# A change to a kernel

A Trainium2 kernel in Tile. Each change is traced through the code before it is run; then its result is given, and at the end why.

## The inputs

From the reference program:

~~~python
kernel_name = 'mk_adj_ffn_d2_adj_256_031f82'
~~~

The reference program's inputs, by name, type and shape:

~~~text
x: float32 [32, 512, 256]
adj: int32 [32, 512, 512]
L0_gnn_W: float32 [4, 256, 64]
L0_gnn_a_src: float32 [4, 5, 64]
L0_gnn_a_dst: float32 [4, 5, 64]
L0_gnn_bias: float32 [4, 64]
L0_gnn_ln_gamma: float32 [4, 64]
L0_gnn_ln_beta: float32 [4, 64]
L0_ffn_W_in: float32 [256, 1160]
L0_ffn_conv_w: float32 [640, 4]
L0_ffn_conv_b: float32 [640]
L0_ffn_dt_bias: float32 [8]
L0_ffn_A_log: float32 [8]
L0_ffn_D: float32 [8]
L0_ffn_norm_w: float32 [512]
L0_ffn_W_out: float32 [512, 256]
L0_ffn_W_lin: float32 [256, 256]
L0_ffn_b_lin: float32 [256]
L1_gnn_W: float32 [256, 256]
L1_gnn_a: float32 [512]
L1_ffn_W_ih: float32 [1024, 256]
L1_ffn_W_hh: float32 [1024, 256]
L1_ffn_b_ih: float32 [1024]
L1_ffn_b_hh: float32 [1024]
L1_ffn_W_lin: float32 [2, 256]
L1_ffn_b_lin: float32 [2]
L1_ffn_fw_att: float32 [1, 256]
L1_ffn_bw_att: float32 [1, 256]
~~~

## The kernel

This version passes the check below. Parts that the changes do not touch are left out, as marked.

~~~python
import itertools
from contextlib import ExitStack
import concourse.bass as bass
import concourse.tile as tile
from concourse import mybir
from concourse.masks import make_identity
from concourse._compat import with_exitstack
F32 = mybir.dt.float32
I32 = mybir.dt.int32
BF16 = mybir.dt.bfloat16
U8 = mybir.dt.uint8
AF = mybir.ActivationFunctionType
ALU = mybir.AluOpType
AX = mybir.AxisListType
PSUM = bass.MemoryType.PSUM
DRAM = bass.MemoryType.DRAM
P = 128
N = 512
NT = N // P
D = 256
DK = D // P
H0, HO, T0 = 4, 64, 5
DI, DS, NH, HD = 512, 64, 8, 64
NC = DI // P
DIN = 2 * DI + 2 * DS + NH
# ... lines 26 to 32 stand in the diff
CH = 16
class Consts:
    pass
def setup_consts(nc, const):
    c = Consts()
    c.ident = const.tile([P, P], F32, name="ident")
    make_identity(nc, c.ident)
# ... lines 40 to 42 left out
def rstd_of(nc, small, c, var, n, eps, scale=1.0):
    ve = small.tile([P, n], F32, tag=f"ve{n}", name="ve")
    nc.gpsimd.tensor_scalar(ve, var, scale, eps, ALU.mult, ALU.add)
    rs = small.tile([P, n], F32, tag=f"rs{n}", name="rs")
    nc.gpsimd.tensor_tensor(rs, ve, c.mhalf[:, :n], ALU.pow)
    return rs
def layernorm(nc, small, c, dst, src, n):
    st = small.tile([P, n, 6], F32, tag=f"bnst{n}", name="bnst")
    mv = small.tile([P, n, 2], F32, tag=f"bnmv{n}", name="bnmv")
# ... lines 52 to 54 left out
    rs = rstd_of(nc, small, c, mv[:, :, 1], n, LN_EPS)
    for i in range(n):
        nc.vector.tensor_scalar(
            dst[:, i, :], src[:, i, :], mv[:, i, 0:1], rs[:, i : i + 1], ALU.subtract, ALU.mult
        )
def layers_per_batch(ctx, tc, c, a, X3, odd=None):
    nc = tc.nc
# ... lines 62 to 69 stand in the diff
        t = (pool or wp).tile([P, src.shape[0] // P, cols], F32, name=name)
        nc.sync.dma_start(out=t, in_=src.rearrange("(k p) c -> p k c", p=P))
        return t
    def load_row(src, name):
        t = wp.tile([P, src.shape[1]], F32, name=name)
        nc.sync.dma_start(out=t, in_=src.to_broadcast([P, src.shape[1]]))
        return t
    tri = wp.tile([P, P], F32, name="tri")
    late = wp.tile([P, P], F32, name="late")
    ones = wp.tile([P, P], F32, name="ones")
    nc.gpsimd.memset(ones, 1.0)
    nc.gpsimd.affine_select(
# ... lines 82 to 107 stand in the diff
    wset = setup.enter_context(tc.tile_pool(name="wset", bufs=1))
    w0 = load_k(a.w0, D, "w0")
    w0t = load_k(a.w0t, D, "w0t", wset)
    asrc = load_k(a.asrc, T0, "asrc", wset)
    adst = load_k(a.adst, T0, "adst", wset)
    bias0 = load_row(a.bias0, "bias0")
    gamma = load_row(a.gamma, "gamma")
    beta = load_row(a.beta, "beta")
# ... lines 116 to 122 stand in the diff
    woutt = load_k(a.woutt, DI, "woutt", wset)
    wlin = load_k(a.wlin, D, "wlin", wset)
    blin = load_row(a.blin, "blin")
    w1 = load_k(a.w1, D, "w1")
    w1t = load_k(a.w1t, D, "w1t", wset)
    a1 = load_k(a.a1, 2, "a1", wset)
    def score_weights0(vec, half, name):
        pw = bank(name)
        for k in range(DK):
            for j in range(H0 // 2):
                r0 = half * HO
                n = (k * (H0 // 2) + j) * T0
                nc.tensor.matmul(
                    pw[:, n : n + T0],
                    w0t[r0 : r0 + HO, j, k * P : (k + 1) * P],
                    vec[r0 : r0 + HO, j, :],
                    start=True, stop=True,
                )
        return pw[:, : DK * (H0 // 2) * T0].rearrange("p (k j t) -> p k j t", k=DK, t=T0)
# ... lines 142 to 165 left out
    else:
        sw0 = wp.tile([P, DK, 32 + 4 * H0], F32, name="sw0")
        sw1 = wp.tile([P, DK, 32 + 4], F32, name="sw1")
# ... lines 169 to 182 left out
        for k in range(DK):
            pw = score_weights1(k)
            for to, n, f in ((2, 0, 0.8), (35, 0, 0.8), (0, 1, 0.8), (1, 1, 0.2), (32, 1, 0.8), (33, 1, 0.2), (34, 1, 0.8)):
                nc.vector.tensor_scalar(sw1[:, k, to : to + 1], pw[:, n : n + 1], f, None, ALU.mult)
        sgn0 = wp.tile([3 * H0, 1], F32, name="sgn0")
        nc.vector.memset(sgn0, 1.0)
        nc.vector.memset(sgn0[: 2 * H0], -1.0)
        sgn1 = wp.tile([3, 1], F32, name="sgn1")
        nc.vector.memset(sgn1, 1.0)
        nc.vector.memset(sgn1[:2], -1.0)
        neg1 = wp.tile([P, 1], F32, name="neg1")
        nc.vector.memset(neg1, -1.0)
        neghalf = wp.tile([P, 1], F32, name="neghalf")
        nc.vector.memset(neghalf, -0.5)
        sall = wp.tile([P, nb, H0 + 1, NT], F32, name="sall")
        chk = wp.tile([P, nb], F32, name="chk")
        mall0 = wp.tile([4 * H0, nb], F32, name="mall0")
# ... lines 200 to 205 stand in the diff
    nc.vector.tensor_scalar(convb, convb, 0.5, None, ALU.mult)
    aneg = wp.tile([P, NH], F32, name="aneg")
    nc.scalar.activation(aneg, alog, AF.Exp)
    nc.vector.tensor_scalar(aneg, aneg, -1.0, None, ALU.mult)
    wc = wp.tile([P, NC, D], F32, name="wc")
    for cc in range(NC):
        pw = bank(f"pwc{cc}")
        for k in range(DK):
            nc.tensor.matmul(
                pw[:, :D], woutt[:, k, cc * P : (cc + 1) * P], wlin[:, k, :],
                start=(k == 0), stop=(k == DK - 1),
            )
        nc.vector.tensor_scalar(wc[:, cc, :], pw[:, :D], normw[:, cc, :], None, ALU.mult)
    setup.close()
# ... lines 220 to 225 stand in the diff
            pt = bank(f"p{name}_{k}", pool)
            for i in range(NT):
                nc.tensor.transpose(
                    pt[:, i * P : (i + 1) * P], src[:, i, k * P : (k + 1) * P], c.ident
                )
            nc.scalar.copy(dst[:, k, :], pt)
        return dst
    def project(dst, xT, w, name, pool):
        for j in range(NT // 2):
            pp = bank(f"p{name}_{j}", pool)
            for i in range(2):
                it = 2 * j + i
                for k in range(DK):
                    nc.tensor.matmul(
                        pp[:, i * D : (i + 1) * D], xT[:, k, it * P : (it + 1) * P], w[:, k, :],
                        start=(k == 0), stop=(k == DK - 1),
                    )
            nc.scalar.copy(dst[:, 2 * j : 2 * j + 2, :].rearrange("p i d -> p (i d)"), pp)
    def scores(w, msk, pbc, bias, pool, name):
        for it in range(NT):
# ... lines 246 to 248 left out
    def softmax_T(w, wT, slope, sums, pool, name):
        mx = small.tile([P, NT], F32, tag=f"mx{slope}", name=f"mx{name}")
        for it in range(NT):
# ... lines 252 to 259 left out
        for it in range(NT):
# ... lines 261 to 264 left out
            pt = bank(f"pT{name}_{it}", pool)
# ... lines 266 to 272 left out
    def after0(b, state, x, o, hn):
        of = o.rearrange("p i d -> p (i d)")
# ... lines 275 to 277 left out
        G = NT * H0
        og = o.rearrange("p i (h e) -> p (i h) e", h=H0)
        mean = small.tile([P, G], F32, tag="mean", name=f"mean{b}")
        nc.vector.tensor_reduce(mean, og, AX.X, ALU.add)
        nc.vector.tensor_scalar(mean, mean, 1.0 / HO, None, ALU.mult)
        nc.vector.tensor_tensor(og, og, mean.unsqueeze(2).to_broadcast([P, G, HO]), ALU.subtract)
        yield
        sq = two.tile([P, NT, D], F32, tag="rowa", name=f"sq{b}")
        nc.scalar.activation(sq, o, AF.Square)
        vs = small.tile([P, G], F32, tag="vs", name=f"vs{b}")
        nc.vector.tensor_reduce(vs, sq.rearrange("p i (h e) -> p (i h) e", h=H0), AX.X, ALU.add)
        rs = rstd_of(nc, small, c, vs, G, 1e-6, scale=1.0 / HO)
        nc.vector.tensor_tensor(og, og, rs.unsqueeze(2).to_broadcast([P, G, HO]), ALU.mult)
        nc.gpsimd.tensor_tensor(o, o, gamma.unsqueeze(1).to_broadcast([P, NT, D]), ALU.mult)
        nc.gpsimd.tensor_tensor(x, x, o, ALU.add)
        state["x"] = x
        yield
# ... lines 295 to 301 stand in the diff
        nc.gpsimd.tensor_tensor(x, x, beta.unsqueeze(1).to_broadcast([P, NT, D]), ALU.add)
# ... lines 303 to 309 stand in the diff
        hn = one.tile([P, NT, D], F32, tag="hn", name=f"hn{b}")
        project(hn, xT, w0, f"hn{b}", psa)
        yield
        ed = one.tile([P, N], F32, tag="ed", name=f"ed{b}")
        esn = one.tile([P, NT, H0 * T0], F32, tag="esn", name=f"esn{b}")
        ped = bank(f"ped{b}", psa)
        for k in range(DK):
            nc.tensor.matmul(ped, wad[:, k, :], xT[:, k, :], start=(k == 0), stop=(k == DK - 1))
        nc.scalar.copy(ed, ped)
        pes = bank(f"pes{b}", psa)
        for it in range(NT):
            for k in range(DK):
                nc.tensor.matmul(
                    pes[:, it * P : (it + 1) * P], xT[:, k, it * P : (it + 1) * P], was[:, k, :],
                    start=(k == 0), stop=(k == DK - 1),
                )
        nc.scalar.copy(esn, pes.rearrange("p (i r) -> p i r", i=NT)[:, :, : H0 * T0])
        yield
        sums = small.tile([P, H0, NT], F32, tag="sums", name=f"sums{b}")
        avT = two.tile([P, 2, N], F32, tag="rowa", name=f"avT{b}")
        for h in range(H0):
# ... lines 331 to 343 left out
            pa = bank(f"pav{b}_{h}", psa)
# ... lines 345 to 351 left out
        rinv = small.tile([P, NT, H0], F32, tag="rinv", name=f"rinv{b}")
        nc.vector.reciprocal(rinv, sums.rearrange("p h i -> p i h"))
        o = two.tile([P, NT, D], F32, tag="rowa", name=f"o{b}")
        for j in range(NT // 2):
            pt = bank(f"pavT{b}_{j}", psa)
            for i in range(2):
                it = 2 * j + i
                for hp in range(2):
                    nc.tensor.transpose(
                        pt[:, i * D + hp * P : i * D + (hp + 1) * P],
                        avT[:, hp, it * P : (it + 1) * P], c.ident,
                    )
            nc.vector.tensor_tensor(
                o[:, 2 * j : 2 * j + 2, :].rearrange("p i (h e) -> p (i h) e", h=H0),
                pt.rearrange("p (i e) -> p i e", e=HO),
                rinv[:, 2 * j : 2 * j + 2, :].rearrange("p i h -> p (i h)").unsqueeze(2).to_broadcast([P, 2 * H0, HO]),
                ALU.mult,
            )
        nc.gpsimd.tensor_tensor(o, o, bias0.unsqueeze(1).to_broadcast([P, NT, D]), ALU.add)
        yield
        state["msk1"] = msk1
        yield from after0(b, state, x, o, hn)
    def exponents(gT, sw, sgn, most, n, tag, name):
        pr = bank(f"pr{name}", psa)
        for k in range(DK):
            nc.tensor.matmul(pr[: 32 + 4 * n], sw[:, k, :], gT[:, k, :], start=(k == 0), stop=(k == DK - 1))
        nc.vector.tensor_reduce(most, pr[32 : 32 + 4 * n], AX.X, ALU.max)
        mx = small.tile([3 * n, 1], F32, tag=f"mx{tag}", name=f"mx{name}")
# ... lines 380 to 385 stand in the diff
                pc[:, j * 2 * n : (j + 1) * 2 * n], rows[: 2 * n, j * P : (j + 1) * P], c.ident[: 2 * n, : 2 * n]
# ... lines 387 to 421 stand in the diff
                nc.tensor.matmul(
                    pm[:, i * P : (i + 1) * P], msk[:, i, j * P : (j + 1) * P], identb, start=True, stop=True
                )
            nc.scalar.copy(adjT[:, j, :], pm)
# ... lines 426 to 432 stand in the diff
                it = 2 * j + i
                for k in range(DK):
                    nc.tensor.matmul(
                        pp[:, i * D : (i + 1) * D], xT[:, k, it * P : (it + 1) * P], w0[:, k, :],
                        start=(k == 0), stop=(k == DK - 1),
                    )
            nc.scalar.copy(hn[:, 2 * j : 2 * j + 2, :].rearrange("p i d -> p (i d)"), pp)
# ... lines 440 to 471 stand in the diff
        yield
        state["adjT"] = adjT
# ... lines 474 to 497 stand in the diff
        nc.scalar.activation(ee, ee, AF.Exp)
        u = small.tile([P, NT, NH], F32, tag="u", name=f"u{b}")
        nc.vector.tensor_scalar(u, ee, 2.0, None, ALU.add)
        nc.vector.reciprocal(u, u)
        nc.vector.tensor_tensor(u, u, ee, ALU.mult)
        u2 = small.tile([P, NT, NH], F32, tag="u2", name=f"u2{b}")
        nc.vector.tensor_tensor(u2, u, u, ALU.mult)
        q = small.tile([P, NT, NH], F32, tag="q", name=f"q{b}")
        nc.vector.tensor_scalar(q, u2, 2.0 / 17, None, ALU.mult)
        for m in (15, 13, 11, 9, 7, 5, 3):
            nc.vector.scalar_tensor_tensor(q, q, 2.0 / m, u2, ALU.add, ALU.mult)
# ... lines 509 to 544 stand in the diff
                nc.tensor.matmul(
                    pz, win[:, k, col : col + P], mT[:, k, :], start=(k == 0), stop=(k == DK - 1)
                )
            return pz
        zs = two.tile([P, NC, N], F32, tag="wide", bufs=4 if odd is not None else 3, name=f"zs{b}")
        for cc in range(NC):
            pz = channels(cc * P, f"pz{b}_{cc}")
            th = two.tile([P, N], F32, tag="th", name=f"thz{b}_{cc}")
            nc.scalar.activation(th, pz, AF.Tanh)
            nc.vector.scalar_tensor_tensor(zs[:, cc, :], th, 1.0, pz, ALU.add, ALU.mult)
            yield
        xh = two.tile([P, NC, N], F32, tag="wide", bufs=4 if odd is not None else 3, name=f"xh{b}")
        bT = one.tile([DS, N], F32, tag="bT", name=f"bT{b}")
        cT = one.tile([P, N], F32, tag="cT", name=f"cT{b}")
        for cc in range(NC + 1):
            pz = channels(DI + cc * P, f"px{b}_{cc}")
            acc = two.tile([P, N], F32, tag="acc", name=f"acc{b}_{cc}")
# ... lines 562 to 577 left out
        xdt = two.tile([P, NT, DI], F32, tag="wide", bufs=4 if odd is not None else 3, name=f"xdt{b}")
        for s in range(NT):
            px = bank(f"pxd{b}_{s}")
            for cc in range(NC):
                nc.tensor.transpose(
                    px[:, cc * P : (cc + 1) * P], xh[:, cc, s * P : (s + 1) * P], c.ident
                )
            nc.vector.tensor_tensor(
                xdt[:, s, :].rearrange("p (h e) -> p h e", h=NH),
                px.rearrange("p (h e) -> p h e", h=NH),
                dt[:, s, :].unsqueeze(2).to_broadcast([P, NH, HD]),
                ALU.mult,
            )
        yield
        pbn = bank(f"pbn{b}")
        for i in range(NT - 1):
            nc.tensor.transpose(pbn[:, i * DS : (i + 1) * DS], bT[:, i * P : (i + 1) * P], c.ident[:DS, :DS])
        bn = one.tile([P, NT - 1, 2, DS], F32, tag="bn", name=f"bn{b}")
# ... lines 596 to 633 stand in the diff
            nc.tensor.matmul(
# ... lines 635 to 696 stand in the diff
            nc.tensor.matmul(pss[32 * cc : 32 * (cc + 1), :], ones[:, :32], zs[:, cc, :], start=True, stop=True)
        ssr = one.tile([P, N], F32, tag="ssr", name=f"ssr{b}")
        nc.scalar.copy(ssr, pss)
        pst = bank(f"psc{b}")
        for i in range(NT):
            nc.tensor.matmul(pst[:, i : i + 1], ssr[:, i * P : (i + 1) * P], quart, start=True, stop=True)
        ssc = small.tile([P, NT], F32, tag="ssc", name=f"ssc{b}")
        nc.vector.tensor_copy(ssc, pst[:, :NT])
        rr = rstd_of(nc, small, c, ssc, NT, 1e-5, scale=1.0 / DI)
        yield
        for i in range(NT):
            po = bank(f"po{b}_{i}")
            for cc in range(NC):
                nc.tensor.matmul(
                    po[:, :D], xh[:, cc, i * P : (i + 1) * P], wc[:, cc, :],
                    start=(cc == 0), stop=(cc == NC - 1),
# ... lines 713 to 718 left out
        em = two.tile([P, NT, D], F32, tag="rowa", name=f"em{b}")
# ... lines 720 to 726 left out
    def attention1(b, state):
        x, msk1 = state["x"], state["msk1"]
        xg = two.tile([P, NT, D], F32, tag="rowa", name=f"xg{b}")
        layernorm(nc, small, c, xg, x, NT)
        yield
        gT = transposed(xg, "xT", f"gT{b}", psa)
# ... lines 733 to 736 left out
        for it in range(NT):
# ... lines 738 to 755 left out
        yield from softmax_T(w, qT, 0.2, sum1, psa, f"v{b}")
        rinv1 = small.tile([P, NT], F32, tag="rinv1", name=f"rinv1_{b}")
        nc.vector.reciprocal(rinv1, sum1)
        v = two.tile([P, NT, D], F32, tag="rowa", name=f"ov{b}")
        for it in range(NT):
            po = bank(f"pov{b}_{it}")
            for j in range(NT):
                nc.tensor.matmul(
                    po[:, :D], qT[:, j, it * P : (it + 1) * P], wh[:, j, :],
                    start=(j == 0), stop=(j == NT - 1),
                )
            nc.vector.tensor_scalar(v[:, it, :], po[:, :D], rinv1[:, it : it + 1], None, ALU.mult)
        yield
        yield from after1(b, x, v)
    def plain1(b, state):
        x, adjT = state["x"], state["adjT"]
        xg = two.tile([P, NT, D], F32, tag="rowa", name=f"xg{b}")
        layernorm(nc, small, c, xg, x, NT)
# ... lines 774 to 782 stand in the diff
                it = 2 * j + i
                for k in range(DK):
                    nc.tensor.matmul(
                        pp[:, i * D : (i + 1) * D], gT[:, k, it * P : (it + 1) * P], w1[:, k, :],
                        start=(k == 0), stop=(k == DK - 1),
                    )
            nc.vector.tensor_tensor(
                wb[:, 2 * j : 2 * j + 2, :D], pp.rearrange("p (i d) -> p i d", i=2),
                cols[:, 2 * j : 2 * j + 2, 1:2].to_broadcast([P, 2, D]), ALU.mult,
# ... lines 792 to 805 stand in the diff
            nc.vector.tensor_scalar(sums, po[:, D : D + 1], TINY, None, ALU.max)
            rinv = small.tile([P, 1], F32, tag="rinv1", name=f"rinv1_{b}_{it}")
            nc.vector.reciprocal(rinv, sums)
            nc.vector.tensor_scalar(v[:, it, :], po[:, :D], rinv, None, ALU.mult)
# ... lines 810 to 832 stand in the diff
        nc.vector.tensor_scalar(good, rf, 2.0 * TINY, None, ALU.is_ge)
        nc.vector.scalar_tensor_tensor(good, rf, HUGE, good, ALU.is_le, ALU.mult)
        fine = wp.tile([P, 2], F32, name="fine")
        nc.vector.memset(fine, 1.0)
        nc.vector.tensor_reduce(fine[:, 0:1], good, AX.X, ALU.min)
        nc.vector.tensor_scalar(chk, chk, 0.25 * NT * N, None, ALU.is_equal)
        nc.vector.tensor_reduce(fine[:, 1:2], chk, AX.X, ALU.min)
        nc.vector.tensor_tensor(fine[:, 0:1], fine[:, 0:1], fine[:, 1:2], ALU.mult)
        for most, n in ((mall0, H0), (mall1, 1)):
            pair = wp.tile([4 * n, n], F32, name=f"pair{n}")
            nc.vector.tensor_tensor(pair, c.ident[: 4 * n, 2 * n : 3 * n], c.ident[: 4 * n, 3 * n : 4 * n], ALU.add)
            pf = bank(f"pmost{n}")
            nc.tensor.matmul(pf[:nb, :n], most, pair, start=True, stop=True)
            low = wp.tile([nb, n], F32, name=f"low{n}")
            nc.vector.tensor_scalar(low, pf[:nb, :n], EXP_MAX, None, ALU.is_le)
            nc.vector.tensor_reduce(fine[:nb, 1:2], low, AX.X, ALU.min)
# ... lines 849 to 852 left out
def recurrence(ctx, tc, c, a, X3, out):
    nc = tc.nc
    T = X3.shape[0]
    Q, J = 4, 64
    WA, WB = 3 * J, J + 2
    W = WA + WB
    wp = ctx.enter_context(tc.tile_pool(name="rw", bufs=1))
    xp_ = ctx.enter_context(tc.tile_pool(name="rx", bufs=2))
    st = ctx.enter_context(tc.tile_pool(name="rs", bufs=3))
    ch = ctx.enter_context(tc.tile_pool(name="rc", bufs=2))
    small = ctx.enter_context(tc.tile_pool(name="rsm", bufs=2))
    psg = ctx.enter_context(tc.tile_pool(name="psg", bufs=3, space=PSUM))
    psx = ctx.enter_context(tc.tile_pool(name="psx", bufs=2, space=PSUM))
# ... lines 866 to 911 left out
    one = wp.tile([P, GB], F32, name="one")
# ... lines 913 to 926 left out
    NX = CH // 4
    def normalised(t0, out_):
# ... lines 929 to 945 left out
        def turn(n):
            pt = psx.tile([P, DK, P], F32, tag="px", name=f"pxt{t0}_{n}")
            for k in range(DK):
                nc.tensor.transpose(pt[:, k, :], xs[n][:, k * P : (k + 1) * P], c.ident)
            xT = xp_.tile([P, DK, P], F32, tag=f"xT{n}", name=f"xTr{t0}_{n}")
# ... lines 951 to 953 left out
    def results(t0, hh, gh, pp):
# ... lines 955 to 960 left out
        todo = []
        n = CH // 2
        for s in (slice(0, n), slice(n, CH)):
            r = R[:, t0 + s.start : t0 + s.stop, :]
            pf = pp[:, s.start : s.stop, :]
            pb = pp[:, s.start + 1 : s.stop + 1, :]
            m = gh[:, s, :]
            bc = [P, n, J]
# ... lines 969 to 983 left out
        for (s, e, _), p in zip(PARTS, pg):
# ... lines 985 to 988 left out
        for (s, e, _), p in zip(PARTS, pg):
# ... lines 990 to 1002 left out
    with tc.manual_schedule(engines={mybir.EngineType.PE, mybir.EngineType.DVE, mybir.EngineType.Activation}):
        xT = [None] * NX
# ... lines 1005 to 1014 left out
        pp = ch.tile([P, CH + 1, J], F32, tag="pp", name="pp0")
        nc.vector.memset(pp[:, 0, :], 0.0)
        h = hh = gh = None
        for t in range(T + 1):
            s = t % CH
            last = t == T
            if s == 0 and not last:
# ... lines 1022 to 1025 left out
                if t:
                    xT, nxt = nxt, [None] * NX
                    pp = ch.tile([P, CH + 1, J], F32, tag="pp", name=f"pp{t0}")
# ... lines 1029 to 1089 left out
def kernel_body(ctx: ExitStack, tc: tile.TileContext, a, out):
    nc = tc.nc
    nb = a.x.shape[0]
    const = ctx.enter_context(tc.tile_pool(name="const", bufs=1))
# ... lines 1094 to 1096 left out
    odd = const.tile([1, 1], I32, name="odd")
# ... lines 1098 to 1164 left out
~~~

## The check

Each version is built for the chip and then run in the instruction-level simulator with its race detector on. The run must end, and the outputs must be finite and agree with the reference within bounds. A version can fail by a data race, a semaphore race, a deadlock, NaN or inf, wrong values, a read of memory that it has not written, or a refusal by the build. The simulator fills memory that was never written with NaN and refuses most reads of bytes that still belong to an earlier tile. Tile gives a tile its slot at its first write; tiles of one tag take their slots in the order in which the code first writes them, while other ready work may be reordered; a deadlock over slots is found when the kernel is built.

## Change 1, to the kernel above

~~~diff
--- before.py
+++ after.py
@@ -26,7 +26,6 @@
 NEG = -1.0e9
 LN_EPS = 1e-5
 MIN_F32 = -3.0e38
-LOW = -1.0e30
 TINY, HUGE = 1.0e-25, 1.0e37
 EXP_MAX = 80.0
 GB = 32
@@ -62,8 +61,8 @@
     nb = a.x.shape[0]
     wp = ctx.enter_context(tc.tile_pool(name="wp", bufs=1))
     small = ctx.enter_context(tc.tile_pool(name="small", bufs=3))
-    psa = ctx.enter_context(tc.tile_pool(name="psa", bufs=3, space=PSUM))
-    psr = ctx.enter_context(tc.tile_pool(name="psr", bufs=5, space=PSUM))
+    psa = ctx.enter_context(tc.tile_pool(name="psa", bufs=4, space=PSUM))
+    psr = ctx.enter_context(tc.tile_pool(name="psr", bufs=4, space=PSUM))
     def bank(name, pool=psr):
         return pool.tile([P, 512], F32, tag="bank", name=name)
     def load_k(src, cols, name, pool=None):
@@ -82,26 +81,10 @@
         tri, ones, pattern=[[1, P]], base=0, channel_multiplier=-1, compare_op=ALU.is_ge, fill=0.0,
     )
     nc.vector.tensor_tensor(late, ones, tri, ALU.subtract)
-    masked = wp.tile([P, P], BF16, name="masked")
-    nc.vector.tensor_scalar(masked, late, LOW, None, ALU.mult)
     identb = wp.tile([P, P], BF16, name="identb")
     nc.vector.tensor_copy(identb, c.ident)
     lane = wp.tile([P, 32], F32, name="lane")
     nc.vector.tensor_reduce(lane, c.ident.rearrange("p (i k) -> p k i", k=32), AX.X, ALU.add)
-    low = wp.tile([P, 1], F32, name="low")
-    high = wp.tile([P, 1], F32, name="high")
-    nhigh = wp.tile([P, 1], F32, name="nhigh")
-    nc.vector.tensor_reduce(low, lane[:, :NH], AX.X, ALU.add)
-    nc.vector.tensor_reduce(high, lane[:, NH : 2 * NH], AX.X, ALU.add)
-    nc.vector.tensor_scalar(nhigh, high, -1.0, None, ALU.mult)
-    ofhead = wp.tile([P, NH], F32, name="ofhead")
-    nc.vector.tensor_tensor(ofhead, lane[:, :NH], lane[:, NH : 2 * NH], ALU.add)
-    ofpair = wp.tile([P, NC], F32, name="ofpair")
-    nc.vector.tensor_reduce(ofpair, lane[:, :NH].rearrange("p (c two) -> p c two", two=2), AX.X, ALU.add)
-    odd_ = wp.tile([P, 2], F32, name="odd_")
-    nc.vector.tensor_reduce(odd_, lane[:, :NH].rearrange("p (c two) -> p two c", two=2), AX.X, ALU.add)
-    halves = wp.tile([P, 2, DS], F32, name="halves")
-    nc.vector.tensor_copy(halves, odd_.unsqueeze(2).to_broadcast([P, 2, DS]))
     quart = wp.tile([P, 1], F32, name="quart")
     nc.vector.tensor_copy(quart, lane[:, 0:1])
     setup = ExitStack()
@@ -116,7 +99,8 @@
     win = load_k(a.win, DIN, "win")
     convw = load_k(a.convw, 4, "convw")
     convb = load_k(a.convb, 1, "convb")
-    dtb = load_row(a.dtb, "dtb")
+    dtb = wp.tile([NH, 1], F32, name="dtb")
+    nc.sync.dma_start(out=dtb, in_=a.dtb.rearrange("o h -> h o"))
     alog = load_row(a.alog, "alog")
     dcol = load_k(a.dcol, 1, "dcol")
     normw = load_k(a.normw, 1, "normw", wset)
@@ -200,6 +184,8 @@
         mall1 = wp.tile([4, nb], F32, name="mall1")
     da = wp.tile([P, NT, 32], F32, name="da")
     nc.gpsimd.memset(da, 0.0)
+    came = wp.tile([P, NT - 1, NC, 2, HD], F32, name="came")
+    nc.gpsimd.memset(came, 0.0)
     for k in range(DK):
         nc.vector.tensor_scalar(win[:, k, 0:DI], win[:, k, 0:DI], 0.5, None, ALU.mult)
     nc.vector.tensor_scalar(convw, convw, 0.5, None, ALU.mult)
@@ -220,6 +206,7 @@
     io = ctx.enter_context(tc.tile_pool(name="io", bufs=2))
     one = ctx.enter_context(tc.tile_pool(name="one", bufs=1))
     two = ctx.enter_context(tc.tile_pool(name="two", bufs=2))
+    way = ctx.enter_context(tc.tile_pool(name="way", bufs=2, space=DRAM))
     def transposed(src, tag, name, pool):
         dst = one.tile([P, DK, N], F32, tag=tag, name=name)
         for k in range(DK):
@@ -295,7 +282,7 @@
     def attention0(b, state):
         adj = io.tile([P, NT, N], I32, tag="adj", bufs=1, name=f"adj{b}")
         nc.sync.dma_start(out=adj, in_=a.adj[b].rearrange("(i p) j -> p i j", p=P))
-        x = io.tile([P, NT, D], F32, tag="x", bufs=3, name=f"x{b}")
+        x = io.tile([P, NT, D], F32, tag="x", bufs=4, name=f"x{b}")
         nc.sync.dma_start(out=x, in_=a.x[b].rearrange("(i p) d -> p i d", p=P))
         xn = two.tile([P, NT, D], F32, tag="rowa", name=f"xn{b}")
         layernorm(nc, small, c, xn, x, NT)
@@ -303,7 +290,7 @@
         msk = one.tile([P, T0 + 1, NT, N], U8, tag="msk", name=f"msk{b}")
         for t in range(T0 + 1):
             nc.vector.tensor_scalar(msk[:, t], adj, float(t), None, ALU.is_equal)
-        msk1 = two.tile([P, NT, N], U8, tag="msk1", bufs=3, name=f"msk1_{b}")
+        msk1 = two.tile([P, NT, N], U8, tag="msk1", bufs=4, name=f"msk1_{b}")
         nc.vector.tensor_scalar(msk1, adj, 0.0, None, ALU.is_gt)
         yield
         xT = transposed(xn, "xT", f"xT{b}", psa)
@@ -380,6 +367,8 @@
         nc.vector.tensor_tensor(mx, most[: 3 * n], sgn, ALU.mult)
         rows = one.tile([3 * n, N], F32, tag=f"rows{tag}", name=f"rows{name}")
         nc.scalar.activation(rows, pr[: 3 * n], AF.Exp, bias=mx)
+        line = way.tile([1, n * N], F32, tag=f"line{tag}", name=f"line{name}")
+        nc.scalar.dma_start(out=line.rearrange("o (h l) -> (o h) l", h=n), in_=rows[2 * n :])
         pc = bank(f"pc{name}", psa)
         for j in range(NT):
             nc.tensor.transpose(
@@ -387,35 +376,41 @@
             )
         cols = small.tile([P, NT, 2 * n], F32, tag=f"cols{tag}", name=f"cols{name}")
         nc.vector.tensor_copy(cols.rearrange("p j r -> p (j r)"), pc[:, : NT * 2 * n])
-        return rows, cols
-    def weighted(rows, cols, n, h, adjT, name):
-        pb = bank(f"pb{name}", psa)
-        r = 2 * n + h
-        nc.tensor.matmul(pb, c.ident[: 3 * n, r : r + 1].to_broadcast([3 * n, P]), rows, start=True, stop=True)
-        w = two.tile([P, NT, N], F32, tag="w", name=f"w{name}")
-        for j in range(NT):
-            u = two.tile([P, N], F32, tag="u", name=f"u{name}_{j}")
-            nc.scalar.activation(u, pb, AF.Relu, bias=neg1, scale=cols[:, j, h : h + 1])
-            nc.vector.scalar_tensor_tensor(w[:, j, :], u, 1.0, adjT[:, j, :], ALU.add, ALU.mult)
+        return line, cols
+    def spread(line, h, n, name):
+        rb = two.tile([P, 2, N], F32, tag="rb", name=f"rb{name}")
+        nc.sync.dma_start(
+            out=rb[:, :n, :].rearrange("p h l -> p (h l)"),
+            in_=line[:, h * N : (h + n) * N].to_broadcast([P, n * N]),
+        )
+        return rb[:, :n, :]
+    def weighted(rb, cols, h, j, adjT, name):
+        n = rb.shape[1]
+        w = two.tile([P, 2, N], F32, tag="w", bufs=4, name=f"w{name}_{j}")
+        for k in range(n):
+            nc.scalar.activation(w[:, k, :], rb[:, k, :], AF.Relu, bias=neg1, scale=cols[:, j, h + k : h + k + 1])
+        nc.vector.scalar_tensor_tensor(
+            w[:, :n, :], w[:, :n, :], 1.0, adjT[:, j : j + 1, :].to_broadcast([P, n, N]), ALU.add, ALU.mult
+        )
         return w
     def plain0(b, state):
         adj = io.tile([P, NT, N], I32, tag="adj", bufs=1, name=f"adj{b}")
         nc.sync.dma_start(out=adj, in_=a.adj[b].rearrange("(i p) j -> p i j", p=P))
-        x = io.tile([P, NT, D], F32, tag="x", bufs=3, name=f"x{b}")
+        x = io.tile([P, NT, D], F32, tag="x", bufs=4, name=f"x{b}")
         nc.sync.dma_start(out=x, in_=a.x[b].rearrange("(i p) d -> p i d", p=P))
         xn = two.tile([P, NT, D], F32, tag="rowa", name=f"xn{b}")
         layernorm(nc, small, c, xn, x, NT)
         nc.gpsimd.tensor_tensor(x, x, beta.unsqueeze(1).to_broadcast([P, NT, D]), ALU.add)
         msk = one.tile([P, NT, N], BF16, tag="msk", name=f"msk{b}")
         nc.vector.tensor_scalar(msk, adj, 1.0, None, ALU.is_equal)
-        sq = two.tile([P, NT, N], BF16, tag="w", name=f"sqa{b}")
+        sq = two.tile([P, NT, N], BF16, tag="w", bufs=4, name=f"sqa{b}")
         nc.scalar.activation(sq, adj, AF.Square, bias=neghalf, accum_out=chk[:, b : b + 1])
         yield
         xT = transposed(xn, "xT", f"xT{b}", psa)
         yield
-        rows, cols = exponents(xT, sw0, sgn0, mall0[:, b : b + 1], H0, "0", f"a{b}")
-        yield
-        adjT = two.tile([P, NT, N], U8, tag="adjT", bufs=3, name=f"adjT{b}")
+        line, cols = exponents(xT, sw0, sgn0, mall0[:, b : b + 1], H0, "0", f"a{b}")
+        yield
+        adjT = two.tile([P, NT, N], U8, tag="adjT", bufs=4, name=f"adjT{b}")
         for j in range(NT):
             pm = bank(f"pm{b}_{j}", psa)
             for i in range(NT):
@@ -426,7 +421,7 @@
             if j % 2:
                 yield
         hn = one.tile([P, NT, D], F32, tag="hn", name=f"hn{b}")
-        hb = one.tile([P, NT, H0, HO + 1], F32, tag="hb", name=f"hb{b}")
+        hb = one.tile([P, NT, H0, HO], F32, tag="hb", name=f"hb{b}")
         for j in range(NT // 2):
             pp = bank(f"phn{b}_{j}", psa)
             for i in range(2):
@@ -440,32 +435,65 @@
             for i in range(2):
                 it = 2 * j + i
                 nc.vector.tensor_tensor(
-                    hb[:, it, :, :HO], pp[:, i * D : (i + 1) * D].rearrange("p (h e) -> p h e", h=H0),
+                    hb[:, it], pp[:, i * D : (i + 1) * D].rearrange("p (h e) -> p h e", h=H0),
                     cols[:, it, H0:].unsqueeze(2).to_broadcast([P, H0, HO]), ALU.mult,
                 )
-        nc.vector.tensor_copy(hb[:, :, :, HO], cols[:, :, H0:])
+        yield
+        avT = two.tile([P, 2, N], F32, tag="rowa", name=f"avT{b}")
+        sums = sall[:, b, :H0, :]
+        for q in range(2):
+            rb = spread(line, 2 * q, 2, f"{b}_{q}")
+            pa = bank(f"pav{b}_{q}", psa)
+            psu = bank(f"psu{b}_{q}", psa)
+            for m in range(NT // 2):
+                ws = [weighted(rb, cols, 2 * q, j, adjT, f"{b}_{q}") for j in (2 * m, 2 * m + 1)]
+                yield
+                for t, w in enumerate(ws):
+                    j = 2 * m + t
+                    for k in range(2):
+                        nc.tensor.matmul(
+                            pa[k * HO : (k + 1) * HO, :], hb[:, j, 2 * q + k, :], w[:, k, :],
+                            start=(j == 0), stop=(j == NT - 1),
+                        )
+                for k in range(2):
+                    h = 2 * q + k
+                    for t, w in enumerate(ws):
+                        j, r = 2 * m + t, 32 * (2 * k + t)
+                        nc.tensor.matmul(
+                            psu[r : r + 32, :], cols[:, j, H0 + h : H0 + h + 1].to_broadcast([P, 32]), w[:, k, :],
+                            start=(m == 0), stop=(m == NT // 2 - 1),
+                        )
+                yield
+            nc.scalar.copy(avT[:, q, :], pa)
+            avs = two.tile([P, N], F32, tag="avs", bufs=1, name=f"avs{b}_{q}")
+            nc.scalar.copy(avs, psu)
+            pst = bank(f"psut{b}_{q}", psa)
+            for i in range(NT):
+                nc.tensor.transpose(pst[:, i * P : (i + 1) * P], avs[:, i * P : (i + 1) * P], c.ident)
+            nc.vector.tensor_reduce(
+                sums[:, 2 * q : 2 * q + 2, :],
+                pst.rearrange("p (i k t r) -> p k i t r", i=NT, k=2, t=2)[:, :, :, :, 0], AX.X, ALU.add,
+            )
+            yield
+        nc.vector.tensor_scalar(sums, sums, TINY, None, ALU.max)
+        rinv = small.tile([P, NT, H0], F32, tag="rinv", name=f"rinv{b}")
+        nc.vector.reciprocal(rinv, sums.rearrange("p h i -> p i h"))
         yield
         o = two.tile([P, NT, D], F32, tag="rowa", name=f"o{b}")
-        for h in range(H0):
-            w = weighted(rows, cols, H0, h, adjT, f"{b}_{h}")
-            yield
-            pa = bank(f"pav{b}_{h}", psa)
-            for i in range(NT):
-                for j in range(NT):
-                    nc.tensor.matmul(
-                        pa[:, i * (HO + 1) : (i + 1) * (HO + 1)], w[:, j, i * P : (i + 1) * P], hb[:, j, h, :],
-                        start=(j == 0), stop=(j == NT - 1),
+        for j in range(NT // 2):
+            pt = bank(f"pavT{b}_{j}", psa)
+            for i in range(2):
+                it = 2 * j + i
+                for hp in range(2):
+                    nc.tensor.transpose(
+                        pt[:, i * D + hp * P : i * D + (hp + 1) * P],
+                        avT[:, hp, it * P : (it + 1) * P], c.ident,
                     )
-                if i % 2:
-                    yield
-            pav = pa[:, : NT * (HO + 1)].rearrange("p (i e) -> p i e", i=NT)
-            sums = sall[:, b, h, :]
-            nc.vector.tensor_scalar(sums, pav[:, :, HO], TINY, None, ALU.max)
-            rinv = small.tile([P, NT], F32, tag="rinv", name=f"rinv{b}_{h}")
-            nc.vector.reciprocal(rinv, sums)
             nc.vector.tensor_tensor(
-                o[:, :, h * HO : (h + 1) * HO], pav[:, :, :HO],
-                rinv.unsqueeze(2).to_broadcast([P, NT, HO]), ALU.mult,
+                o[:, 2 * j : 2 * j + 2, :].rearrange("p i (h e) -> p (i h) e", h=H0),
+                pt.rearrange("p (i e) -> p i e", e=HO),
+                rinv[:, 2 * j : 2 * j + 2, :].rearrange("p i h -> p (i h)").unsqueeze(2).to_broadcast([P, 2 * H0, HO]),
+                ALU.mult,
             )
             yield
         nc.gpsimd.tensor_tensor(o, o, bias0.unsqueeze(1).to_broadcast([P, NT, D]), ALU.add)
@@ -474,24 +502,25 @@
         yield from after0(b, state, x, o, hn)
     def mamba(b, state):
         x = state["x"]
-        xm = two.tile([P, NT, D], F32, tag="row", bufs=1, name=f"xm{b}")
+        xm = two.tile([P, NT, D], F32, tag="bc", name=f"xm{b}")
         layernorm(nc, small, c, xm, x, NT)
         nc.gpsimd.tensor_tensor(x, x, blin.unsqueeze(1).to_broadcast([P, NT, D]), ALU.add)
         yield
         mT = transposed(xm, "mT", f"mT{b}", psr)
         yield
         pd = bank(f"pdt{b}")
-        for i in range(NT):
-            for k in range(DK):
-                nc.tensor.matmul(
-                    pd[:, i * NH : (i + 1) * NH], mT[:, k, i * P : (i + 1) * P], win[:, k, DIN - NH :],
-                    start=(k == 0), stop=(k == DK - 1),
-                )
-        raw = small.tile([P, NT, NH], F32, tag="raw", name=f"raw{b}")
-        nc.vector.tensor_tensor(
-            raw, pd[:, : NT * NH].rearrange("p (i h) -> p i h", h=NH),
-            dtb.unsqueeze(1).to_broadcast([P, NT, NH]), ALU.add,
-        )
+        for k in range(DK):
+            nc.tensor.matmul(pd[:NH], win[:, k, DIN - NH :], mT[:, k, :], start=(k == 0), stop=(k == DK - 1))
+        dtr = one.tile([NH, N], F32, tag="ssr", name=f"dtr{b}")
+        nc.scalar.activation(dtr, pd[:NH], AF.Identity, bias=dtb)
+        def columns(rows, name):
+            pt = bank(f"p{name}")
+            for i in range(NT):
+                nc.tensor.transpose(pt[:, i * NH : (i + 1) * NH], rows[:, i * P : (i + 1) * P], c.ident[:NH, :NH])
+            t = small.tile([P, NT, NH], F32, tag=name[:3], name=name)
+            nc.vector.tensor_copy(t.rearrange("p i h -> p (i h)"), pt[:, : NT * NH])
+            return t
+        raw = columns(dtr, f"raw{b}")
         yield
         ee = small.tile([P, NT, NH], F32, tag="ee", name=f"ee{b}")
         nc.vector.scalar_tensor_tensor(ee, raw, -1.0, raw, ALU.mult, ALU.min)
@@ -509,36 +538,29 @@
         nc.vector.scalar_tensor_tensor(q, q, 2.0, u, ALU.add, ALU.mult)
         dt = small.tile([P, NT, NH], F32, tag="dt", name=f"dt{b}")
         nc.vector.scalar_tensor_tensor(dt, raw, 0.0, q, ALU.max, ALU.add)
-        nc.vector.tensor_tensor(
-            da[:, :, : 2 * NH].rearrange("p i (two h) -> p i two h", two=2),
-            dt.unsqueeze(2).to_broadcast([P, NT, 2, NH]),
-            aneg.unsqueeze(1).unsqueeze(1).to_broadcast([P, NT, 2, NH]), ALU.mult,
-        )
+        nc.vector.tensor_tensor(da[:, :, :NH], dt, aneg.unsqueeze(1).to_broadcast([P, NT, NH]), ALU.mult)
         yield
         pcs = bank(f"pcs{b}")
         for i in range(NT):
-            nc.tensor.matmul(pcs[32 * i : 32 * (i + 1), :P], da[:, i, :], tri, start=True, stop=True)
-        lhs = one.tile([P, P], F32, tag="lhs", name=f"lhs{b}")
-        nc.vector.tensor_scalar(lhs, pcs[:, :P], nhigh, low, ALU.mult, ALU.add)
-        rl = one.tile([P, P], F32, tag="rl", name=f"rl{b}")
-        nc.vector.tensor_scalar(rl, pcs[:, :P], low, high, ALU.mult, ALU.add)
-        ec = one.tile([P, P], F32, tag="ec", name=f"ec{b}")
-        nc.scalar.activation(ec, pcs[:, :P], AF.Exp)
+            nc.tensor.matmul(pcs[:32, i * P : (i + 1) * P], da[:, i, :], tri, start=True, stop=True)
+        csr = one.tile([NH, 2, N], F32, tag="csr", name=f"csr{b}")
+        nc.scalar.copy(csr[:, 0, :], pcs[:NH])
+        nc.scalar.activation(csr[:, 1, :], pcs[:NH], AF.Exp)
+        line = way.tile([1, 2 * NH * N], F32, tag="line", name=f"line{b}")
+        nc.scalar.dma_start(out=line.rearrange("o (a h l) -> (o h) a l", a=2, h=NH), in_=csr)
+        cs = columns(csr[:, 0, :], f"cs_{b}")
         pdc = bank(f"pdc{b}")
         nc.tensor.matmul(pdc[:, : NT * NH], late, da[:, :, :NH], start=True, stop=True)
         nc.tensor.matmul(pdc[:, NT * NH : 2 * NT * NH], ones, da[:, :, :NH], start=True, stop=True)
         dec = small.tile([P, 2, NT, NH], F32, tag="dec", name=f"dec{b}")
         nc.scalar.activation(dec.rearrange("p a i h -> p (a i h)"), pdc[:, : 2 * NT * NH], AF.Exp)
         yield
-        rhs = one.tile([P, NH, P], F32, tag="rhs", name=f"rhs{b}")
-        nc.vector.tensor_tensor(
-            rhs, rl.unsqueeze(1).to_broadcast([P, NH, P]), ofhead.unsqueeze(2).to_broadcast([P, NH, P]), ALU.mult
-        )
-        ecp = one.tile([P, NC, P], F32, tag="ecp", name=f"ecp{b}")
-        nc.gpsimd.tensor_tensor(
-            ecp, ec.unsqueeze(1).to_broadcast([P, NC, P]), ofpair.unsqueeze(2).to_broadcast([P, NC, P]), ALU.mult
-        )
-        yield
+        ce = one.tile([P, NC, N - P], F32, tag="ce", name=f"ce{b}")
+        for k in range(2):
+            nc.sync.dma_start(
+                out=ce[k * DS : (k + 1) * DS],
+                in_=line[:, NH * N :].rearrange("o (c two l) -> o c two l", two=2, l=N)[:, :, k, P:].to_broadcast([DS, NC, N - P]),
+            )
         def channels(col, name):
             pz = bank(name)
             for k in range(DK):
@@ -596,38 +618,30 @@
         nc.scalar.copy(
             bn, pbn[:, : (NT - 1) * DS].rearrange("p (i n) -> p i n", n=DS).unsqueeze(2).to_broadcast([P, NT - 1, 2, DS])
         )
-        xdd = one.tile([P, NT - 1, DI], F32, tag="xdd", name=f"xdd{b}")
+        xdd = two.tile([P, NT - 1, DI], F32, tag="wide" if odd is not None else "xdd", bufs=4 if odd is not None else 1, name=f"xdd{b}")
         for i in range(NT - 1):
             nc.gpsimd.tensor_tensor(
                 xdd[:, i, :].rearrange("p (h e) -> p h e", h=NH), xdt[:, i, :].rearrange("p (h e) -> p h e", h=NH),
                 dec[:, 0, i, :].unsqueeze(2).to_broadcast([P, NH, HD]), ALU.mult,
             )
         yield
-        came = one.tile([P, NT - 1, DI], F32, tag="came", name=f"came{b}")
         for i in range(NT - 1):
             pst = bank(f"pst{b}_{i}")
             nc.tensor.matmul(pst, bn[:, i].rearrange("p two n -> p (two n)"), xdd[:, i, :], start=True, stop=True)
-            if i == 0:
-                nc.scalar.copy(came[:, 0, :], pst)
-            else:
-                nc.vector.tensor_tensor(
-                    came[:, i, :].rearrange("p (h e) -> p h e", h=NH),
-                    came[:, i - 1, :].rearrange("p (h e) -> p h e", h=NH),
-                    dec[:, 1, i, :].unsqueeze(2).to_broadcast([P, NH, HD]), ALU.mult,
-                )
-                nc.vector.tensor_tensor(came[:, i, :], came[:, i, :], pst, ALU.add)
+            for k in range(2):
+                r = slice(k * DS, (k + 1) * DS)
+                new = pst[r].rearrange("p (c two e) -> p c two e", two=2, e=HD)[:, :, k, :]
+                if i == 0:
+                    nc.scalar.copy(came[r, 0, :, k, :], new)
+                else:
+                    nc.vector.tensor_tensor(
+                        came[r, i, :, k, :], came[r, i - 1, :, k, :],
+                        dec[r, 1, i, :].rearrange("p (c two) -> p c two", two=2)[:, :, k].unsqueeze(2).to_broadcast([DS, NC, HD]),
+                        ALU.mult,
+                    )
+                    nc.vector.tensor_tensor(came[r, i, :, k, :], came[r, i, :, k, :], new, ALU.add)
             yield
-        ce = one.tile([P, NT - 1, NC, P], F32, tag="ce", name=f"ce{b}")
-        for i in range(1, NT):
-            pe = bank(f"pe{b}_{i}")
-            nc.tensor.matmul(
-                pe, halves[32 * i : 32 * (i + 1)].rearrange("p two n -> p (two n)"),
-                ecp[32 * i : 32 * (i + 1)].rearrange("p c l -> p (c l)"), start=True, stop=True,
-            )
-            nc.vector.tensor_tensor(
-                ce[:, i - 1], pe.rearrange("p (c l) -> p c l", c=NC),
-                cT[:, i * P : (i + 1) * P].unsqueeze(1).to_broadcast([P, NC, P]), ALU.mult,
-            )
+        nc.gpsimd.tensor_tensor(ce, ce, cT[:, P:].unsqueeze(1).to_broadcast([P, NC, N - P]), ALU.mult)
         yield
         pcb = bank(f"pcb{b}")
         for i in range(NT):
@@ -635,62 +649,57 @@
                 pcb[:, i * P : (i + 1) * P], bT[:, i * P : (i + 1) * P], cT[:DS, i * P : (i + 1) * P],
                 start=True, stop=True,
             )
-        def decayed(q, j):
-            g = two.tile([P, 2, 4, P], F32, tag="g", name=f"g{b}_{q}_{j}")
-            pds = [bank(f"pd{b}_{q}_{i}") for i in (2 * j, 2 * j + 1)]
-            for pd in pds:
-                nc.tensor.matmul(pd, identb, masked.unsqueeze(1).to_broadcast([P, 4, P]), start=True, stop=False)
-            for i, pd in zip((2 * j, 2 * j + 1), pds):
-                nc.tensor.matmul(
-                    pd, lhs[32 * i : 32 * (i + 1)],
-                    rhs[32 * i : 32 * (i + 1), 4 * q : 4 * (q + 1), :].rearrange("p h l -> p (h l)"),
-                    start=False, stop=True,
-                )
-            for i, pd in enumerate(pds):
-                nc.scalar.activation(g[:, i].rearrange("p h l -> p (h l)"), pd, AF.Exp)
+        nc.vector.tensor_tensor(
+            pcb.rearrange("p (i l) -> p i l", i=NT), pcb.rearrange("p (i l) -> p i l", i=NT),
+            tri.unsqueeze(1).to_broadcast([P, NT, P]), ALU.mult,
+        )
+        def decayed(cc):
+            bc = two.tile([P, 2, N], F32, tag="bc", name=f"bc{b}_{cc}")
+            nc.sync.dma_start(
+                out=bc.rearrange("p h l -> p (h l)"),
+                in_=line[:, 2 * cc * N : 2 * (cc + 1) * N].to_broadcast([P, 2 * N]),
+            )
+            g = two.tile([P, NT, 2, P], F32, tag="g", name=f"g{b}_{cc}")
+            for i in range(NT):
+                for k in range(2):
+                    nc.scalar.activation(
+                        g[:, i, k, :], bc[:, k, i * P : (i + 1) * P], AF.Relu,
+                        bias=cs[:, i, 2 * cc + k : 2 * cc + k + 1], scale=-1.0,
+                    )
+            nc.scalar.activation(g, g, AF.Exp, scale=-1.0)
             nc.vector.tensor_tensor(
-                g, g,
-                pcb[:, 2 * j * P : 2 * (j + 1) * P].rearrange("p (i l) -> p i l", i=2).unsqueeze(2).to_broadcast([P, 2, 4, P]),
-                ALU.mult,
+                g, g, pcb.rearrange("p (i l) -> p i l", i=NT).unsqueeze(2).to_broadcast([P, NT, 2, P]), ALU.mult
             )
             return g
-        todo = [(q, j) for q in range(2) for j in range(NT // 2)]
         def finish(cc, py):
             y = xh[:, cc, :]
             nc.vector.scalar_tensor_tensor(y, y, dcol[:, cc, :], py, ALU.mult, ALU.add)
             nc.gpsimd.tensor_tensor(y, y, zs[:, cc, :], ALU.mult)
-            nc.scalar.activation(zs[:, cc, :], y, AF.Square)
-        ahead = [decayed(*todo[0])]
-        yield
-        for n, (q, j) in enumerate(todo):
-            if n + 1 < len(todo):
-                ahead.append(decayed(*todo[n + 1]))
+            if cc % 2:
+                nc.scalar.activation(zs[:, cc - 1 : cc + 1, :], xh[:, cc - 1 : cc + 1, :], AF.Square)
+        ahead = [decayed(0)]
+        yield
+        for cc in range(NC):
+            if cc + 1 < NC:
+                ahead.append(decayed(cc + 1))
                 yield
             g = ahead.pop(0)
-            if j == 0:
-                pys = [bank(f"py{b}_{2 * q + m}") for m in range(2)]
-            for i in range(2 * j, 2 * j + 2):
-                for k in range(4):
-                    h, r = 4 * q + k, k % 2
+            py = bank(f"py{b}_{cc}")
+            for i in range(NT):
+                for k in range(2):
+                    h = 2 * cc + k
                     nc.tensor.matmul(
-                        pys[k // 2][r * HD : (r + 1) * HD, i * P : (i + 1) * P],
-                        xdt[:, i, h * HD : (h + 1) * HD], g[:, i - 2 * j, k, :],
+                        py[k * HD : (k + 1) * HD, i * P : (i + 1) * P],
+                        xdt[:, i, h * HD : (h + 1) * HD], g[:, i, k, :],
                         start=(i == 0), stop=False,
                     )
-            for i in range(max(1, 2 * j), 2 * j + 2):
-                for k in range(4):
-                    h, r = 4 * q + k, k % 2
-                    nc.tensor.matmul(
-                        pys[k // 2][r * HD : (r + 1) * HD, i * P : (i + 1) * P],
-                        came[r * DS : (r + 1) * DS, i - 1, h * HD : (h + 1) * HD],
-                        ce[r * DS : (r + 1) * DS, i - 1, h // 2, :],
-                        start=False, stop=(i == NT - 1),
-                    )
+            for i in range(1, NT):
+                nc.tensor.matmul(
+                    py[:, i * P : (i + 1) * P], came[:, i - 1, cc].rearrange("p two e -> p (two e)"), ce[:, cc, (i - 1) * P : i * P],
+                    start=False, stop=(i == NT - 1),
+                )
             yield
-            if j == 0:
-                continue
-            for m, py in enumerate(pys):
-                finish(2 * q + m, py)
+            finish(cc, py)
             yield
         pss = bank(f"pss{b}")
         for cc in range(NC):
@@ -774,9 +783,9 @@
         yield
         gT = transposed(xg, "xT", f"gT{b}", psa)
         yield
-        rows, cols = exponents(gT, sw1, sgn1, mall1[:, b : b + 1], 1, "1", f"v{b}")
-        yield
-        wb = one.tile([P, NT, D + 1], F32, tag="wb", name=f"wb{b}")
+        line, cols = exponents(gT, sw1, sgn1, mall1[:, b : b + 1], 1, "1", f"v{b}")
+        yield
+        wb = one.tile([P, NT, D + 1], F32, tag="hb", name=f"wb{b}")
         for j in range(NT // 2):
             pp = bank(f"pwh{b}_{j}", psa)
             for i in range(2):
@@ -792,14 +801,18 @@
             )
         nc.vector.tensor_copy(wb[:, :, D], cols[:, :, 1])
         yield
-        w = weighted(rows, cols, 1, 0, adjT, f"v{b}")
-        yield
+        rb = spread(line, 0, 1, f"v{b}")
+        ws = []
+        for j in range(NT):
+            ws.append(weighted(rb, cols, 0, j, adjT, f"v{b}"))
+            if j % 2:
+                yield
         v = two.tile([P, NT, D], F32, tag="rowa", name=f"ov{b}")
         for it in range(NT):
             po = bank(f"pov{b}_{it}", psa)
             for j in range(NT):
                 nc.tensor.matmul(
-                    po[:, : D + 1], w[:, j, it * P : (it + 1) * P], wb[:, j, :],
+                    po[:, : D + 1], ws[j][:, 0, it * P : (it + 1) * P], wb[:, j, :],
                     start=(j == 0), stop=(j == NT - 1),
                 )
             sums = sall[:, b, H0, it : it + 1]
@@ -810,23 +823,29 @@
             yield
         yield from after1(b, x, v)
     first, second = (attention0, attention1) if odd is None else (plain0, plain1)
-    STEPS_MAMBA, STEPS_ATT = 28, 50 if odd is None else 36
+    STEPS_MAMBA, STEPS_0, STEPS_1 = 34, 42 if odd is None else 22, 8 if odd is None else 11
+    BEHIND = 0.0
     states = [{} for _ in range(nb)]
-    for b in range(-1, nb + 1):
-        m = mamba(b, states[b]) if 0 <= b < nb else iter(())
-        att = itertools.chain(
-            second(b - 1, states[b - 1]) if b > 0 else (),
-            first(b + 1, states[b + 1]) if b + 1 < nb else (),
-        )
-        n_m = n_att = 0
-        m_on = att_on = True
-        while m_on or att_on:
-            if m_on and (not att_on or n_m * STEPS_ATT <= n_att * STEPS_MAMBA):
-                m_on = next(m, "end") != "end"
-                n_m += m_on
-            else:
-                att_on = next(att, "end") != "end"
-                n_att += att_on
+    def stream(parts):
+        for at, until, make, steps, b in parts:
+            yield at
+            for n, _ in enumerate(make(b, states[b])):
+                yield at + (until - at) * (n + 1) / steps
+            assert n + 1 == steps, (n + 1, steps)
+    share = STEPS_1 / (STEPS_0 + STEPS_1)
+    atts = [(-1.0, -0.5, first, STEPS_0, 0), (-0.5, 0.0, first, STEPS_0, 1)]
+    for b in range(nb):
+        at = b + BEHIND
+        if b:
+            atts.append((at, at + share, second, STEPS_1, b - 1))
+        if b + 2 < nb:
+            atts.append((at + share, at + 1.0, first, STEPS_0, b + 2))
+    atts.append((nb, nb + 0.5, second, STEPS_1, nb - 1))
+    streams = [stream([(b, b + 1, mamba, STEPS_MAMBA, b) for b in range(nb)]), stream(atts)]
+    at = [next(t) for t in streams]
+    while min(at) < 2 * nb:
+        n = at.index(min(at))
+        at[n] = next(streams[n], 2 * nb)
     if odd is not None:
         rf = sall.rearrange("p b h i -> p (b h i)")
         good = wp.tile([P, nb * (H0 + 1) * NT], F32, name="good")
~~~

### Trace

1. Hunks in order.
   - `LOW`, `masked`, `ofhead`, `halves` and kin are dropped.
   - PSUM pools go from 3+5 to 4+4 banks.
   - `dtb` becomes [8,1]; `came` [P,3,4,2,64] moves to `wp`, zeroed once; a DRAM pool `way` is added.
   - `x`, `msk1` and `adjT` get 4 buffers.
   - `exponents` writes a DRAM `line`; `spread` and `weighted` work from a broadcast `rb`; tag "w" has 4 slots of [P,2,N].
   - `plain0` uses banks `pa`, `psu`, `pst` and tiles `avT`, `avs`.
   - In `mamba`, `dtr`, `columns`, `csr`, `line` and `ce` are rebuilt; `xdd` joins tag "wide"; `decayed` and the `py` loops are new.
   - `plain1` uses tag "hb" and a list `ws`. The driver becomes two streams with asserted step counts.

2. PSUM capacity and slots. 4+4 banks of 2 KiB is exactly 8. In `plain0` each `q` holds `pa`, `psu`, then `pst`: three of four, and `pa` and `psu` are copied out before the next `q`. `mamba` holds `pcb` plus one `py`, with short-lived others, in four `psr` slots. No holder waits for a fifth bank.

3. Do the four sums in `psu` disturb each other's accumulation? `r = 32 * (2 * k + t)` gives 0, 32, 64, 96, one quadrant each, with `start=(m == 0)` and 32 output rows from the broadcast lhsT. The Trainium skill's PSUM page states that groups in different quadrants of one bank are independent. `pa` uses rows 0-63 and 64-127, likewise disjoint. All 128 rows of both banks are written before the copies.

4. Does the reduction pick the right rows? After the transposes, column i*128 + 64k + 32t + r holds row 64k+32t+r of chunk i. `(i k t r)` gives r=32; index 0 and a reduction over t yield [P,2,4], matching `sums[:, 2*q:2*q+2, :]`. `avT[:, q]` row 64k+e is head 2q+k, so `o` gets heads in order. These indices are right.

5. DRAM rows. `rows[2 * n :]` is [n,512], n = 4 or 1, and `line` receives it whole. `spread` reads heads 2q and 2q+1 at `h*N`. The write is a scalar-queue DMA and the read a sync-queue DMA; could the read go early? `line` is a pool tile, and Tile derives that dependency and its completion wait from the tile accesses. `relu(row*col - 1) + 1` keeps the old formula. The race closes.

6. Tag "w" slots. `sq` is [P,4,512] bf16, 4096 bytes, as is [P,2,512] fp32. `plain0` keeps two alive per `m`. `plain1` keeps four until the last `it`: exactly four slots, and nothing else in the attention stream writes that tag meanwhile. For n=1 only `[:, :1, :]` is written, and `ws[j][:, 0, ...]` is all that is read. No unwritten half is touched.

7. Time steps. `pd[:NH]` takes K=128, M=8, N=512; `dtr` adds the per-row bias; `columns` transposes [8,128] blocks with an 8×8 identity. The tag "ssr" has one slot: `dtr` ends with its transposes, before the later `ssr`. The first `da` write still covers all NH heads, and the remaining columns are zero from the memset.

8. Cumulative sums. `pcs[:32, i*P:(i+1)*P]` is four single-matmul groups in one quadrant. Each clears bits but not data, and none accumulates later, so values survive. `csr` halves go to `line` at a*4096 + h*512 + l. `(o h)` joins a size-1 axis with h, eight rows of [2,512]. `ce` reads offset 4096 onward, head 2c+k, columns 128..511: [64,4,384] in each half. `bc` reads heads 2cc and 2cc+1. All inside 8192 elements.

9. Decay values. `relu(cs_s - cs_l)` then `exp(-·)` gives exp(cs_l - cs_s) for l >= s, since `da` is nonpositive. For l < s it gives 1, and `pcb` has been multiplied by `tri`, which is zero there. No overflow: the exponent never exceeds 0. In PSUM the in-place product has one PSUM input and fp32 output, legal for VectorE.

10. Block-diagonal `came`. For k=0 rows 0-63 write only the `k` plane 0, for k=1 rows 64-127 only plane 1; the other planes stay zero from setup, on every batch. `py` then contracts 128 rows of `came[:, i-1, cc]` with `ce[:, cc, ...]`, so each half sees only its head. Indices i=1..3 read came 0..2 and ce columns 0, 128, 256. In bank `py`, i=0 starts each half; i=1..3 find clear bits and overwrite; the M=128 matmul afterwards adds. Right.

11. Other slots. "wide" with four slots holds `zs`, `xh`, `xdt`, `xdd`, four live, and the next batch's `zs` takes one freed earlier. "bc" serves `xm`, then two `bc` at a time. "hb" alternates `hb` and `wb` in one stream. "rowa": `sq` in `after0` takes the slot of `avT`, whose last reads are the transposes before it. No cycle appears.

12. Step asserts, which would stop the build. `plain0`: 3 before `adjT`, 2, 1 after `hb`, 10 in the q loop, 1, 2, 1, and 2 printed in `after0`: 22. `plain1`: 10 printed before `after1`, which must supply one. `mamba`: 33 printed or implied up to `rr`, given one per trip in the left-out channel loop; the end is left out. The counts agree with 22, 11 and 34 as far as printed.

13. Order of the streams. Both opening `first` parts end at 0.0 before `mamba(0)` can finish, and `first(0)` ends at -0.5, so `state["x"]` is set. `second(b-1)` starts at b; on the tie `index(min)` advances stream 0 first, which finishes `mamba(b-1)`. Batch b+2 writes `x` after `second(b-1)` is traced: four slots suffice. The second opening part needs nb >= 2, which is left out.

14. Space. For `plain`: x +4, adjT +2, bc +4, rb +8, avs +2, csr +4 KiB; against u -4, wb -4, xdd -6 and rhs, ecp, lhs, rl, ec -7.5 KiB and constants near -1. Net growth by this list is about 1.5 KiB; the base total cannot be formed.

15. Forecast. The riskiest new access is the DRAM round trip through `line` across two queues, closed by Tile's dependency tracking on the pool tile. Remaining doubt lies in unseen yields and the space total. A pass is expected.

Verdict before the run: it passes the check (chance of passing: 77 in 100).

### Result

The version passed the check.

## Why change 1 passed

A near version deadlocked:

~~~text
DeadlockException: Deadlock detected!
Tile x4_27424 (needed by I-27425, InstDMACopy from kernel.py::286) is waiting for a slot of tag 'x' of pool 'io' (bufs=4); all of that tag's slots are held by x0_23720, x1_24313, x2_25174, x3_26299.
Tile g0_2_25251 (needed by I-25252, InstActivation from kernel.py::665) is waiting for a slot of tag 'g' of pool 'two' (bufs=2); all of that tag's slots are held by g0_0_25136, g0_1_25149.
Tile xdd0_25107 (needed by I-25108, InstTensorTensor from kernel.py::623) is waiting for a slot of tag 'wide' of pool 'two' (bufs=3); all of that tag's slots are held by xdt0_25076, xh0_25021, zs0_24996.
[cut]
~~~

From that version to this one:

~~~diff
--- before.py
+++ after.py
@@ -619,5 +619,5 @@
             bn, pbn[:, : (NT - 1) * DS].rearrange("p (i n) -> p i n", n=DS).unsqueeze(2).to_broadcast([P, NT - 1, 2, DS])
         )
-        xdd = two.tile([P, NT, DI], F32, tag="wide", bufs=4 if odd is not None else 3, name=f"xdd{b}")
+        xdd = two.tile([P, NT - 1, DI], F32, tag="wide" if odd is not None else "xdd", bufs=4 if odd is not None else 1, name=f"xdd{b}")
         for i in range(NT - 1):
             nc.gpsimd.tensor_tensor(
@@ -825,5 +825,5 @@
     first, second = (attention0, attention1) if odd is None else (plain0, plain1)
     STEPS_MAMBA, STEPS_0, STEPS_1 = 34, 42 if odd is None else 22, 8 if odd is None else 11
-    BEHIND = 0.5
+    BEHIND = 0.0
     states = [{} for _ in range(nb)]
     def stream(parts):
~~~

The riskiest place is tag `wide`. In `mamba`, `zs`, `xh` and `xdt` stay in use to the last steps: `finish` reads `zs` and `xh`, and the `py` matmuls read `xdt`. `xdd` must be written before `came`, so all four are live together.

The rule, from the task's statement and the message: a tile takes a slot at its first write, and that write waits while every slot of its tag is held. The near version's `xdd` line used tag `wide` with `bufs=4 if odd is not None else 3`. The build with `odd` None therefore had three slots for four tiles. The message says so: `xdd0` waits with `bufs=3`, held by `xdt0`, `xh0`, `zs0`. Those three cannot be freed, since `py` needs `came`, which needs `xdd`.

This version writes `tag="wide" if odd is not None else "xdd"`, with one slot for `xdd` in the None build and four `wide` slots in the other. `xdd` is last read by the `pst` matmuls, so one slot is enough for successive batches.

The waits of `g0_2` and `x4` are likely consequences: `pst` cannot be written, later banks of that tag follow it, and `mamba(0)` never ends, so `x0` is not released. The deadlock is found while building, so nothing reached a chip.

The trace in hindsight. The forecast was right. Step 11 touched the deciding tag but traced one branch: "with four slots holds `zs`, `xh`, `xdt`, `xdd`" is false for `odd` None, where `wide` has 3 slots and `xdd` its own. Step 1's "`xdd` joins tag "wide"" is likewise true only when `odd` is not None. Also there, "alternates `hb` and `wb`" is false: the opening writes three `hb` in a row (batches 0, 1 and 2, since `second` is skipped at b = 0) and the end three `wb`; each is released before the next is needed.

Step 14's net growth follows from its list, 24 - 22.5 = 1.5 KiB, with `bc` +4 taken as two slots of 4 KiB less the removed `row` tag of 4 KiB.

Step 12 rested on left-out yields in the channel loop, `after1` and the end of `mamba`; step 13 on the size of `nb`. The pass settles those counts and the space in the simulator's build.

To carry over. When a tile moves into a shared tag whose slot count depends on a build flag, count the tiles live together against the slots separately for each value of the flag.
